# A change to a kernel

A Trainium2 kernel in raw Bass. Each change is traced through the code before it is run; then its result is given, and at the end why.

## The inputs

The reference program's inputs, by name, type and shape:

~~~text
x: float32 [16, 256, 256]
ctx_1024: float32 [16, 256, 256]
fside_BxSxS_0: float32 [16, 256, 256]
mask_Bx1x1xS2_ik0: int32 [16, 1, 1, 256]
mask_Bx16xSxS_bk1: bool [16, 16, 256, 256]
L0_attn_Wq: float32 [256, 256]
L0_attn_Wk: float32 [256, 256]
L0_attn_Wv: float32 [256, 256]
L0_attn_Wo: float32 [256, 256]
L0_xattn_Wq: float32 [256, 256]
L0_xattn_bq: float32 [256]
L0_xattn_Wk: float32 [256, 256]
L0_xattn_bk: float32 [256]
L0_xattn_Wv: float32 [256, 256]
L0_xattn_bv: float32 [256]
L0_xattn_Wo: float32 [256, 256]
L0_xattn_bo: float32 [256]
L0_ffn_w_router: float32 [256, 64]
L0_ffn_b_router: float32 [64]
L0_ffn_we_gate: float32 [64, 256, 128]
L0_ffn_we_up: float32 [64, 256, 128]
L0_ffn_we_down: float32 [64, 128, 256]
L0_ffn_ws_gate: float32 [256, 128]
L0_ffn_ws_up: float32 [256, 128]
L0_ffn_ws_down: float32 [128, 256]
L1_attn_Wq: float32 [256, 256]
L1_attn_bq: float32 [256]
L1_attn_Wk: float32 [256, 256]
L1_attn_bk: float32 [256]
L1_attn_Wv: float32 [256, 256]
L1_attn_bv: float32 [256]
L1_attn_Wo: float32 [256, 256]
L1_attn_bo: float32 [256]
L1_xattn_Wq: float32 [1024, 256]
L1_xattn_bq: float32 [1024]
L1_xattn_Wk: float32 [1024, 256]
L1_xattn_bk: float32 [1024]
L1_xattn_Wgk: float32 [1024, 256]
L1_xattn_bgk: float32 [1024]
L1_xattn_Wv: float32 [1024, 256]
L1_xattn_bv: float32 [1024]
L1_xattn_Wgv: float32 [1024, 256]
L1_xattn_bgv: float32 [1024]
L1_xattn_Wo: float32 [256, 1024]
L1_xattn_bo: float32 [256]
L1_ffn_gate_w: float32 [8, 256]
L1_ffn_w1: float32 [8, 1024, 256]
L1_ffn_w2: float32 [8, 256, 1024]
~~~

## The kernel

This version passes the check below. Parts that the changes do not touch are left out, as marked.

~~~python
from contextlib import ExitStack
import concourse.bass as bass
from concourse import mybir
F32 = mybir.dt.float32
BF16 = mybir.dt.bfloat16
I32 = mybir.dt.int32
U32 = mybir.dt.uint32
ACT = mybir.ActivationFunctionType
ALU = mybir.AluOpType
AX = mybir.AxisListType
P = 128
B, S, D = 16, 256, 256
H = 16
TT = S // P
DC = D // P
TILES = B * TT
LN_EPS = 1e-5
MASKED = -1e9
LOW = -1e30
# ... lines 20 to 25 stand in the diff
        self.causal, self.rope, self.keymask, self.wide = causal, rope, keymask, wide
        self.biased = name != "L0_attn"
        self.inner = H * dk
        self.kt = keys // P
        self.scale = dk ** -0.5
ATTN = {
    "L0_attn": Attn("L0_attn", 16, S, causal=True),
    "L0_xattn": Attn("L0_xattn", 16, S, keymask=True),
    "L1_attn": Attn("L1_attn", 16, S, causal=True, rope=True),
    "L1_xattn": Attn("L1_xattn", 64, 2 * S, wide=True),
}
def tile_pair(x_res, b):
    return x_res[:, bass.ds(b * TT, TT), :]
class KeyValues:
    RING = 4
    def __init__(self, nc, ctx, tag, ins, kv, banks, first, last):
        def sb(name, shape, dt=F32):
            return ctx.enter_context(nc.sbuf_tensor(f"{tag}_{name}", shape, dt))
        self.sems = []
        def sem(name):
            self.sems.append(nc.alloc_semaphore(name=f"{tag}_{name}"))
            return self.sems[-1]
        self.ins, self.kv, self.first, self.last = ins, kv, first, last
        self.k_ps, self.v_ps = banks[0:4], banks[4:8]
        inner = H * 64
        self.wk = sb("wk", [P, DC, inner])
        self.wgk = sb("wgk", [P, DC, inner])
        self.wv = sb("wv", [P, DC, inner])
        self.wgv = sb("wgv", [P, DC, inner])
        self.bk = sb("bk", [P, 8])
        self.bgk = sb("bgk", [P, 8])
        self.bv = sb("bv", [P, inner])
        self.bgv = sb("bgv", [P, inner])
        self.srcT = [sb(f"srcT{i}", [P, DC, S]) for i in range(2)]
        self.gridT = [sb(f"gridT{i}", [P, DC, S]) for i in range(2)]
        self.k_row = sb("k_row", [P, self.RING, 512])
        self.v_row = sb("v_row", [P, self.RING, 512])
        self.loaded = sem("loaded")
        self.src_in = [sem(f"src_in{i}") for i in range(2)]
        self.k_made = sem("k_made")
        self.v_made = sem("v_made")
        self.k_taken = sem("k_taken")
        self.v_taken = sem("v_taken")
        self.k_kept = [sem(f"k_kept{i}") for i in range(self.RING)]
        self.v_kept = [sem(f"v_kept{i}") for i in range(self.RING)]
        self.loads = [(self.wk, "wk"), (self.wgk, "wgk"), (self.wv, "wv"), (self.wgv, "wgv"),
                      (self.bk, "bk"), (self.bgk, "bgk"), (self.bv, "bv"), (self.bgv, "bgv")]
    def over_sequences(self, eng, body):
        with eng.Fori(0, (self.last - self.first) // 2, 1) as pair:
            for u in range(2):
                body(pair * 2 + u, u)
    def sync(self, sp):
        count = self.last - self.first
        def load_sources(i, u):
            seq = slice(i + self.first, i + self.first + 1) if isinstance(i, int) else bass.ds(i + self.first, 1)
            for dst, key in ((self.srcT, "srcT"), (self.gridT, "gridT")):
                sp.dma_start(dst[u][:, :, :], self.ins[key][seq, :, :].rearrange("b (c p) s -> p (b c) s", p=P)).then_inc(self.src_in[u], 16)
        for i in range(2):
            load_sources(i, i)
        for dst, key in self.loads:
            sp.dma_start(dst[:], self.ins[key]).then_inc(self.loaded, 16)
        def body(i, u):
            for g in range(8):
                r = g % self.RING
                out = self.kv[bass.ds(i + self.first, 1), :, :, :]
                sp.wait_ge(self.k_taken, i * 8 + g + 1 + self.RING)
                sp.dma_start(out[:, g, :, :].rearrange("b p n -> p (b n)"), self.k_row[:, r, :]).then_inc(self.k_kept[r], 16)
                sp.wait_ge(self.v_taken, i * 8 + g + 1 + self.RING)
                sp.dma_start(out[:, 8 + g, :, :].rearrange("b p n -> p (b n)"), self.v_row[:, r, :]).then_inc(self.v_kept[r], 16)
        with sp.Fori(0, count // 2 - 1, 1) as pair:
            for u in range(2):
                body(pair * 2 + u, u)
                sp.wait_ge(self.v_made, (pair * 2 + u) * 8 + 8)
                load_sources(pair * 2 + u + 2, u)
        for i in range(count - 2, count):
            for g in range(8):
                r = g % self.RING
                sp.wait_ge(self.k_taken, i * 8 + g + 1 + self.RING)
                sp.dma_start(self.kv[i + self.first, g, :, :], self.k_row[:, r, :]).then_inc(self.k_kept[r], 16)
                sp.wait_ge(self.v_taken, i * 8 + g + 1 + self.RING)
# ... lines 106 to 158 left out
def wide_attention_phase(nc, c, x_res, ident, ins, kv):
    n_ = c.name
    PAIRS, NS = H // 2, H
    with ExitStack() as ctx:
# ... lines 163 to 165 left out
        def sem(name):
            own_sems.append(nc.alloc_semaphore(name=f"{n_}_{name}"))
            return own_sems[-1]
# ... lines 169 to 233 left out
        with nc.Block() as block:
            @block.sync
            def _(sp):
                def load(b, u):
                    seq = slice(b, b + 1) if isinstance(b, int) else bass.ds(b, 1)
# ... lines 239 to 250 left out
            def _(pool):
                def load_mask(b, s):
                    if exists(b):
                        seq = slice(b, b + 1) if isinstance(b, int) else bass.ds(b, 1)
# ... lines 255 to 284 left out
            def _(dve):
# ... lines 286 to 288 left out
                def statistics(b):
                    if exists(b):
                        for t in range(TT):
                            dve.bn_stats(stats[:, t, :], x_res[:, bass.ds(b * TT + t, 1), :])
# ... lines 293 to 296 left out
                def normalise(b):
                    if exists(b):
                        dve.wait_ge(rstd_ready, b + 1)
                        for t in range(TT):
                            e = dve.tensor_scalar(z[:, t, :], x_res[:, bass.ds(b * TT + t, 1), :], mv[:, t, 0:1], rstd[:, t:t + 1], ALU.subtract, ALU.mult)
# ... lines 302 to 465 left out
def narrow_attention_phase(nc, c, x_res, ident, ins, clear):
# ... lines 467 to 469 left out
    with ExitStack() as ctx:
# ... lines 471 to 473 left out
        def sem(name):
            own_sems.append(nc.alloc_semaphore(name=f"{n}_{name}"))
            return own_sems[-1]
# ... lines 477 to 581 left out
        with nc.Block() as block:
            @block.sync
            def _(sp):
                for dst, key in loads:
                    sp.dma_start(dst[:], ins[key]).then_inc(loaded, 16)
                if c.keymask:
                    def load_src(b, u):
                        seq = ins["srcT"][b:b + 1, :, :] if isinstance(b, int) else ins["srcT"][bass.ds(b, 1), :, :]
# ... lines 590 to 596 left out
                if clear:
                    dst, cleared = clear
                    for i in range(dst.shape[0] // (P * CLEAR)):
                        sp.dma_start(dst[i * P * CLEAR:(i + 1) * P * CLEAR, :].rearrange("(p r) d -> p r d", r=CLEAR),
                                     x_res[:, TILES:TILES + 1, :].to_broadcast([P, CLEAR, D])).then_inc(cleared, 16)
            @block.gpsimd
            def _(pool):
# ... lines 604 to 626 left out
                def key_bias(b):
                    if exists(b):
                        pool.wait_ge(a_ready[K2B % 2], made(b - 2, K2B))
                        seq = slice(b, b + 1) if isinstance(b, int) else bass.ds(b, 1)
# ... lines 631 to 683 left out
            def _(dve):
# ... lines 685 to 688 left out
                def statistics(b):
                    if exists(b):
                        for t in range(TT):
                            dve.bn_stats(stats[:, t, :], x_res[:, bass.ds(b * TT + t, 1), :])
# ... lines 693 to 696 left out
                def normalise(b, u):
                    if exists(b):
                        dve.wait_ge(rstd_ready, b + 1)
                        for t in range(TT):
                            e = dve.tensor_scalar(z[u][:, t, :], x_res[:, bass.ds(b * TT + t, 1), :], mv[:, t, 0:1], rstd[:, t:t + 1], ALU.subtract, ALU.mult)
# ... lines 702 to 975 left out
def expert_phase(nc, layer, x_res, ident, ins, xs, ys, xs_clear, kv_task):
# ... lines 977 to 979 left out
    K = 8 if moe0 else 2
# ... lines 981 to 989 left out
    with ExitStack() as ctx:
# ... lines 991 to 993 left out
        def sem(name):
            own_sems.append(nc.alloc_semaphore(name=f"{n}_{name}"))
            return own_sems[-1]
        bank = [ctx.enter_context(nc.psum_tensor(f"{n}_bank{i}", [P, 512], F32)) for i in range(8)]
        t_ps, y_ps, h_ps = bank[0:2], bank[2:4], bank[4:8]
        slots = sb("slots", [P, TILES, K], U32)
        share = sb("share", [P, TILES, K])
        block_expert = sb("block_expert", [1, PB], U32)
        with ExitStack() as rctx:
            def rb(name, shape, dt=F32):
                return rctx.enter_context(nc.sbuf_tensor(f"{n}_{name}", shape, dt))
            z_all = rb("z_all", [P, TILES, D])
            gate = rb("gate", [P, TILES, E])
            place = rb("place", [P, TILES, E])
            spot = rb("spot", [P, TILES, E])
            top_slots = rb("top_slots", [P, TILES, 8])
# ... lines 1010 to 1018 left out
            gsum = rb("gsum", [P, TILES])
            match = rb("match", [P, TILES, E])
# ... lines 1021 to 1078 left out
            with nc.Block() as block:
# ... lines 1080 to 1110 left out
                def _(dve):
# ... lines 1112 to 1119 left out
                    def statistics(seq):
                        for t in range(TT):
                            dve.bn_stats(stats[:, t, :], x_res[:, bass.ds(seq * TT + t, 1), :])
# ... lines 1123 to 1126 left out
                    def normalise(seq, u):
                        dve.wait_ge(z_kept, seq + 1)
                        dve.wait_ge(rstd_ready, seq + 1)
                        for t in range(TT):
                            e = dve.tensor_scalar(z[u][:, t, :], x_res[:, bass.ds(seq * TT + t, 1), :], mv[:, t, 0:1], rstd[:, t:t + 1], ALU.subtract, ALU.mult)
# ... lines 1132 to 1144 left out
                    def choose(b, sc):
                        gates = gate[:, bass.ds(b * TT, TT), :]
# ... lines 1147 to 1186 left out
                    def number(b):
# ... lines 1188 to 1191 left out
                        dve.tensor_tensor(place[:, bass.ds(b * TT, TT), :], before_me[:, :, :], chosen[:, :, :], ALU.mult)
# ... lines 1193 to 1204 left out
                            number(b)
                @block.scalar
                def _(act):
                    def scores(b, u):
                        act.wait_ge(t_ready, b + 1)
                        act.activation(tile_pair(z_all, b), z[u][:, :, :], ACT.Copy).then_inc(z_kept, 1)
                        act.activation(zT[:, :, :], t_ps[0][:, :].rearrange("p (c q) -> p c q", q=S), ACT.Copy).then_inc(t_act, 1)
                        act.wait_ge(sc_used, b + 1)
                        act.wait_ge(l_ready, b + 1)
                        act.activation(sc2[u][:, :, :], h_ps[u][:, 0:TT * E].rearrange("p (t e) -> p t e", e=E), ACT.Sigmoid if moe0 else ACT.Copy).then_inc(sc_ready, 1)
                    def shared_gate(b):
                        act.wait_ge(s_hidden, b + 1)
                        act.wait_ge(s_formed, b + 1)
                        act.activation(s_gate[:, :], h_ps[3][:, 0:S], ACT.Silu)
                        act.activation(s_up[:, :], h_ps[3][:, S:2 * S], ACT.Copy).then_inc(s_gated, 1)
                    def shared_take(b):
                        act.wait_ge(s_down, b + 2)
                        act.wait_ge(s_added, b + 1)
                        act.activation(s_y[:, :, :], y_ps[0][:, :].rearrange("p (t d) -> p t d", d=D), ACT.Copy).then_inc(s_taken, 1)
                    def step(b, u, last):
                        if moe0:
                            shared_gate(b)
                        if not last:
                            scores(b + 1, 1 - u)
                        if moe0:
                            shared_take(b)
                    scores(0, 0)
                    with act.Fori(0, B // 2 - 1, 1) as pair:
                        for u in range(2):
                            step(pair * 2 + u, u, False)
                    step(B - 2, 0, False)
                    step(B - 1, 1, True)
                @block.tensor
                def _(pe):
                    pe.wait_ge(loaded, 16 * len(rloads))
                    def logits(b, u):
                        pe.wait_ge(z_ready, b + 1)
                        pe.wait_ge(t_act, b + 1)
                        for cc in range(DC):
                            for t in range(TT):
                                e = pe.transpose(t_ps[0][:, cc * S + t * P:cc * S + (t + 1) * P], z[u][:, t, cc * P:(cc + 1) * P], ident[:, :])
                        e.then_inc(t_ready, 1)
                        pe.wait_ge(t_act, b + 2)
                        pe.wait_ge(sc_used, b + 1)
                        for t in range(TT):
                            for cc in range(DC):
                                e = pe.matmul(h_ps[u][:, t * E:(t + 1) * E], zT[:, cc, t * P:(t + 1) * P], wr[:, cc, :], start=cc == 0, stop=cc == DC - 1)
                        e.then_inc(l_ready, 1)
                        if moe0:
                            pe.wait_ge(s_gated, b + 1)
                            for h in range(2):
                                for cc in range(DC):
                                    e = pe.matmul(h_ps[3][:, h * S:(h + 1) * S], ws1[:, cc, h * P:(h + 1) * P], zT[:, cc, :], start=cc == 0, stop=cc == DC - 1)
                            e.then_inc(s_hidden, 1)
                    def shared_down(b):
                        if moe0:
                            pe.wait_ge(s_formed, b + 2)
                            pe.wait_ge(s_taken, b + 1)
                            for t in range(TT):
                                e = pe.matmul(y_ps[0][:, t * D:(t + 1) * D], s_hid[:, t * P:(t + 1) * P], ws2[:, :], start=True, stop=True)
                            e.then_inc(s_down, 1)
                    def ranks(b):
                        pe.wait_ge(chosen_ready, b + 1)
                        flat = chosen[:, :, :].rearrange("p t e -> p (t e)")
                        out = h_ps[2]
                        pe.matmul(out[:, 0:TT * E], earlier[:, :], flat, start=True, stop=False, skip_group_check=True)
                        pe.matmul(out[:, E:TT * E], ones[:, :], flat[:, 0:E], start=False, stop=True, skip_group_check=True)
                        for t in range(TT):
                            e = pe.matmul(out[:, TT * E:(TT + 1) * E], ones[:, :], flat[:, t * E:(t + 1) * E], start=t == 0, stop=t == TT - 1, skip_group_check=True)
                        e.then_inc(rank_ready, 1)
                    logits(0, 0)
                    with pe.Fori(0, B // 2 - 1, 1) as pair:
                        for u in range(2):
                            logits(pair * 2 + u + 1, 1 - u)
                            ranks(pair * 2 + u)
                            shared_down(pair * 2 + u)
                    logits(B - 1, 1)
                    for b in (B - 2, B - 1):
                        ranks(b)
                        shared_down(b)
            owner_ready = sem("p_owner_ready")
            owner_ps = sem("p_owner_ps")
            slots_ready = sem("p_slots_ready")
            scattered = sem("p_scattered")
            e_done = sem("p_e_done")
            routing.close()
            keys = None
            if kv_task:
                keys = KeyValues(nc, rctx, "kv0", kv_task[0], kv_task[1], bank, 0, B // 2)
                own_sems.extend(keys.sems)
            owner_taken = sem("p_owner_taken")
            with nc.Block() as block:
                @block.sync
                def _(sp):
                    if keys:
                        keys.sync(sp)
                @block.scalar
                def _(act):
                    if not moe0:
                        act.activation(gate[:, :, :], gate[:, :, :], ACT.Exp).then_inc(e_done, 1)
                    if keys:
                        keys.scalar(act)
                @block.tensor
                def _(pe):
                    pe.wait_ge(owner_ready, 1)
                    for i in range(2):
                        e = pe.matmul(h_ps[3][0:1, i * P:(i + 1) * P], owner[:, i:i + 1], ident[:, :], start=True, stop=True, skip_group_check=True)
                    e.then_inc(owner_ps, 1)
                    if keys:
                        pe.wait_ge(owner_taken, 1)
                        keys.tensor(pe)
                @block.gpsimd
                def _(pool):
                    pool.wait_ge(slots_ready, 1)
# ... lines 1319 to 1324 stand in the diff
                def _(dve):
                    dve.tensor_tensor(full[:, :, :], base[:, :, None].to_broadcast([P, E, 16]), level[:, None, :].to_broadcast([P, E, 16]), ALU.is_gt)
                    dve.drain()
                    dve.tensor_reduce(blocks[:, :], full[:, :, :], AX.X, ALU.add)
                    dve.drain()
                    src, width, i = blocks, 1, 0
                    while width < E:
                        dve.tensor_copy(upto[i][:, 0:width], src[:, 0:width])
                        dve.tensor_tensor(upto[i][:, width:E], src[:, width:E], src[:, 0:E - width], ALU.add)
                        dve.drain()
                        src, width, i = upto[i], 2 * width, 1 - i
                    ends = src
                    dve.tensor_tensor(first_row[:, :], ends[:, :], blocks[:, :], ALU.subtract)
                    dve.tensor_tensor(begun[:, :, :], ends[:, None, :].to_broadcast([P, 2, E]), block_no[:, :, None].to_broadcast([P, 2, E]), ALU.is_le)
                    dve.drain()
                    dve.tensor_scalar(first_row[:, :], first_row[:, :], float(RB), None, ALU.mult)
                    dve.tensor_reduce(owner[:, :], begun[:, :, :], AX.X, ALU.add)
                    dve.drain()
                    dve.tensor_scalar(owner[:, :], owner[:, :], float(E - 1), None, ALU.min).then_inc(owner_ready, 1)
                    dve.wait_ge(owner_ps, 1)
                    dve.tensor_copy(block_expert[0:1, :], h_ps[3][0:1, 0:PB]).then_inc(owner_taken, 1)
                    dve.tensor_tensor(spot[:, :, :], place[:, :, :], first_row[:, None, :].to_broadcast([P, TILES, E]), ALU.add)
                    dve.drain()
                    dve.scalar_tensor_tensor(place[:, :, :], place[:, :, :], 0.0, spot[:, :, :], ALU.is_gt, ALU.mult)
                    dve.drain()
                    for tile in range(TILES):
                        dve.max(top_slots[:, tile, :], place[:, tile, :])
                    dve.drain()
                    dve.tensor_scalar(slots[:, :, :], top_slots[:, :, 0:K], -1.0, None, ALU.add).then_inc(slots_ready, 1)
                    if keys:
                        keys.vector(dve)
                    if not moe0:
                        dve.wait_ge(e_done, 1)
                        dve.tensor_reduce(gsum[:, :], gate[:, :, :], AX.X, ALU.add)
                        dve.drain()
                        dve.reciprocal(gsum[:, :], gsum[:, :])
                        dve.drain()
                        dve.tensor_tensor(gate[:, :, :], gate[:, :, :], gsum[:, :, None].to_broadcast([P, TILES, E]), ALU.mult)
                    for k in range(K):
                        dve.drain()
                        dve.tensor_tensor(match[:, :, :], place[:, :, :], top_slots[:, :, k:k + 1].to_broadcast([P, TILES, E]), ALU.is_equal)
                        dve.drain()
                        dve.tensor_tensor(match[:, :, :], match[:, :, :], gate[:, :, :], ALU.mult)
                        dve.drain()
                        dve.tensor_reduce(share[:, :, k], match[:, :, :], AX.X, ALU.add)
                    dve.drain()
        w1 = [sb(f"w1_{i}", [P, DC, W1]) for i in range(U)]
        w2 = [sb(f"w2_{i}", [P, NF, D]) for i in range(U)]
        xin = [sb(f"xin{i}", [P, TT, D]) for i in range(U)]
        xT = [sb(f"xT{i}", [P, DC, RB]) for i in range(2)]
        hid = [sb(f"hid{i}", [P, NF, RB]) for i in range(2)]
        sg = [sb(f"sg{i}", [P, RB]) for i in range(2)] if moe0 else None
        yo = [sb(f"yo{i}", [P, TT, D]) for i in range(U)]
        x_in = [sem(f"x_in{i}") for i in range(U)]
        w1_in = [sem(f"w1_in{i}") for i in range(U)]
        w2_in = [sem(f"w2_in{i}") for i in range(U)]
        y_out = [sem(f"y_out{i}") for i in range(U)]
        turned = sem("turned")
        xT_ready = sem("xT_ready")
        h_ready = sem("h_ready")
        sg_ready = sem("sg_ready")
        hid_ready = sem("hid_ready")
        y_ready = sem("y_ready")
        yo_ready = sem("yo_ready")
        TURNED0, XT0, H0, HID0, Y0, YO0 = U, 2, HP * U, HP * 2, U, 2
        GROUPS = NB // U
        def number_of(g, c):
            return g * U + c
        def round_of(g, c):
            return g + c // U
        def exists(g, c):
            return not isinstance(g, int) or 0 <= g * U + c < NB
        def rows_of(rows, g, c):
            if isinstance(g, int):
                return rows[number_of(g, c) * RB:(number_of(g, c) + 1) * RB, :].rearrange("(p t) d -> p t d", t=TT)
            groups = rows[(c // U + 1) * U * RB:, :].rearrange("(g r) d -> g r d", r=U * RB)
            return groups[bass.ds(g - 1, 1), (c % U) * RB:(c % U + 1) * RB, :].rearrange("g (p t) d -> p (g t) d", t=TT)
        def expert(eng, g, c):
            return eng.value_load(block_expert[0:1, bass.ds(number_of(g, c), 1)], min_val=0, max_val=E - 1)
        def over_blocks(eng, body):
            for c in range(U):
                body(0, c)
# ... lines 1407 to 1412 left out
        with nc.Block() as block:
            @block.sync
            def _(sp):
                def load_x(g, c):
                    if exists(g, c):
                        sp.wait_ge(turned, number_of(g, c) + 1)
                        sp.dma_start(xin[c % U][:, :, :], rows_of(xs, g, c)).then_inc(x_in[c % U], 16)
                def load_w2(g, c):
                    if exists(g, c):
                        ex = expert(sp, g, c)
                        sp.wait_ge(y_ready, number_of(g, c) + 1)
                        sp.dma_start(w2[c % U][:, :, :], ins["w2"][bass.ds(ex, 1), :, :].rearrange("e p (f d) -> p (e f) d", d=D)).then_inc(w2_in[c % U], 16)
# ... lines 1425 to 1437 left out
            def _(pool):
                def load_w1(g, c):
                    if exists(g, c):
                        ex = expert(pool, g, c)
                        pool.wait_ge(h_ready, number_of(g, c) * HP + HP)
                        pool.dma_start(w1[c % U][:, :, :], ins["w1"][bass.ds(ex, 1), :, :].rearrange("e p (c f) -> p (e c) f", c=DC)).then_inc(w1_in[c % U], 16)
# ... lines 1444 to 1548 left out
        order = [(2 * pair + t, k) for pair in range(TILES // 2) for k in range(K) for t in range(2)]
# ... lines 1550 to 1553 left out
        with nc.Block() as block:
# ... lines 1555 to 1567 left out
            def _(pool):
                for i, (tile, k) in enumerate(order):
                    if i >= NG:
                        pool.wait_ge(b_used, i - NG + 1)
                    pool.indirect_dma_start(back[:, i % NG, :], None, ys, bass.IndirectOffsetOnAxis(ap=slots[:, tile, k:k + 1], axis=0)).then_inc(b_in[i % NG], 16)
# ... lines 1573 to 1585 left out
def build(nc, ins, out, stages=STAGES):
    with ExitStack() as ctx:
        x_res = ctx.enter_context(nc.sbuf_tensor("x_res", [P, TILES + 2 * TT, D], F32))
# ... lines 1589 to 1592 left out
        with nc.Block() as block:
            @block.sync
            def _(sp):
                sp.dma_start(ident[:, :], ins["ident"]).then_inc(x_in, 16)
                sp.dma_start(x_res[:, 0:TILES, :], ins["x"].rearrange("b (t p) d -> p (b t) d", p=P)).then_inc(x_in, 16)
                sp.wait_ge(x_in, 32)
            @block.gpsimd
            def _(pool):
                pool.memset(x_res[:, TILES:, :], 0.0).then_inc(pad_set, 1)
                pool.wait_ge(pad_set, 1)
        rows = max(PLAN_BLOCKS.values()) * S
        xs = nc.dram_tensor("xs", (rows, D), F32).ap()
# ... lines 1605 to 1611 left out
        for name in phases[:stages]:
            part = inputs_of(name)
            if name in ATTN:
                if ATTN[name].wide:
                    wide_attention_phase(nc, ATTN[name], x_res, ident, part, kv)
                else:
                    narrow_attention_phase(nc, ATTN[name], x_res, ident, part, (xs, cleared) if name == phases[0] else None)
            else:
                expert_phase(nc, name, x_res, ident, part, xs[0:PLAN_BLOCKS[name] * S, :], ys[0:PLAN_BLOCKS[name] * S, :], (cleared, 16 * clears),
                             (inputs_of("L1_xattn"), kv) if name == "L0_ffn" else None)
        with nc.Block() as block:
            @block.sync
            def _(sp):
                sp.dma_start(out.rearrange("b (t p) d -> p (b t) d", p=P), x_res[:, 0:TILES, :]).then_inc(x_out, 16)
                sp.wait_ge(x_out, 16)
def layout(inputs):
# ... lines 1628 to 1682 left out
    gate_up = np.concatenate([g["L0_ffn_we_gate"], g["L0_ffn_we_up"]], axis=2)
    shared_gate_up = np.concatenate([g["L0_ffn_ws_gate"], g["L0_ffn_ws_up"]], axis=1)
# ... lines 1685 to 1710 left out
~~~

## The check

Each version is built for the chip and then run in the instruction-level simulator with its race detector on. The run must end, and the outputs must be finite and agree with the reference within bounds. A version can fail by a data race, a semaphore race, a deadlock, NaN or inf, wrong values, a read of memory that it has not written, or a refusal by the build. The simulator fills memory that was never written with NaN and refuses most reads of bytes that still belong to an earlier tile.

## Change 1, to the kernel above

~~~diff
--- before.py
+++ after.py
@@ -20,6 +20,7 @@
 STAGES = 6
 PLAN_BLOCKS = {"L0_ffn": 192, "L1_ffn": 40}
 CLEAR = 16
+IN_FLIGHT = 8
 class Attn:
     def __init__(self, name, dk, keys, causal=False, rope=False, keymask=False, wide=False):
         self.name, self.dk, self.keys = name, dk, keys
@@ -1319,6 +1320,8 @@
                     pool.wait_ge(xs_clear[0], xs_clear[1])
                     for tile in range(TILES):
                         for k in range(K):
+                            if tile * K + k >= IN_FLIGHT:
+                                pool.wait_ge(scattered, 16 * (tile * K + k - IN_FLIGHT + 1))
                             pool.indirect_dma_start(xs, bass.IndirectOffsetOnAxis(ap=slots[:, tile, k:k + 1], axis=0), z_all[:, tile, :], None).then_inc(scattered, 16)
                     pool.wait_ge(scattered, 16 * TILES * K)
                 @block.vector
~~~

### Trace

1. Hunks in order.
 - Hunk 1 adds the module constant `IN_FLIGHT = 8`. It touches no buffer.
 - Hunk 2 is in the second routing block of `expert_phase`, on the gpsimd queue, inside `for tile` / `for k`. From trip 8 on, it puts `pool.wait_ge(scattered, 16 * (tile * K + k - IN_FLIGHT + 1))` before each scatter. It touches the semaphore `scattered` only; the operands of `indirect_dma_start` stay the same.

2. Names and legality. `IN_FLIGHT` is defined at module level before any call, and the printed code does not rebind it. `K = 8 if moe0 else 2`, `TILES = B * TT = 32`. `tile * K + k` is a Python integer, so each wait has a static value. `wait_ge` by `pool` on this semaphore already exists in the closing `pool.wait_ge(scattered, 16 * TILES * K)`, so the instruction form is not new.

3. Numbers, with n = `tile * K + k`.
 - L0, K=8: n runs 0..255. Trips 0..7 issue without a wait.
 - n=8 (tile 1, k 0) waits for 16; n=9 waits for 32.
 - n=128 (tile 16, k 0) waits for 16·121 = 1936.
 - n=255 waits for 16·248 = 3968, and the closing wait is 4096.
 - L1, K=2: n runs 0..63. n=8 (tile 4, k 0) waits for 16, n=63 waits for 896, and the close is 1024.

4. Can a wait hang? At trip n, scatters 0..n-1 have been issued, so the semaphore will reach 16n, and the threshold is 16(n-7). At n=8 that is 128 available against 16 wanted; at n=255, 4080 against 3968. Every scatter waited on was issued earlier on the same queue. The gates in front, `pool.wait_ge(slots_ready, 1)` and the `xs_clear` wait, are unchanged. DVE raises `slots_ready` before `keys.vector(dve)` and nothing printed on DVE waits for `scattered`, so no cycle forms.

5. Do the added waits expose any data? Each scatter reads `z_all[:, tile, :]` and `slots[:, tile, k:k + 1]` and writes rows of `xs`. No source buffer is reused per trip; there is no ring of eight. The set of scatters is the same, and the closing wait for the full 16·TILES·K still covers them all before the block ends. A wait that is met early therefore harms no bytes, and values and NaN are not at risk.

6. Is each added wait itself well defined? All scatters carry `.then_inc(scattered, 16)` on one semaphore. At n=8, eight DMAs are in flight, numbers 0 to 7, and any of them may raise it. The threshold 16 is meant to say that scatter 0 is complete. On the Trainium skill's DMA page, a DMA's 16 is made of separate +1 writes from engines that finish independently, and where two DMAs in flight share a semaphore, a wait for 16·(k+1) can pass before DMA k has landed because a later DMA supplies part of the count. It prescribes one semaphore per in-flight slot.

7. Could queue order close that suspicion? All the scatters are issued by `pool`, so they are issued in order. The same DMA page denies completion order: nothing orders DMAs across the 16 engines, and placing two on one queue is no substitute for a completion wait. So at n=8 the 16 can be, for example, fifteen increments of scatter 0 and one of scatter 1. No printed line orders scatter 1's increments after the wait. Different increments can meet it, and the same holds at n=128 and n=255 with eight outstanding each time.

8. How do other shared counts in the printed code differ? `loaded` is waited on only at `16 * len(rloads)`, the total; `x_in` at 32 is the total of two; `scattered` originally only at its total. A total can be met by one set of increments only. Where a wait falls mid-stream with DMAs outstanding, the printed code uses a ring of semaphores: `k_kept[r]`, `x_in[c % U]`, and `b_in[i % NG]` in the gather that resembles this loop. The added wait is the mid-stream kind on a single semaphore.

9. Weighing. Deadlock is closed by the count in step 4, and data harm by the unchanged final wait. What remains is the ambiguous wait, first met at tile 1, k 0 of `L0_ffn`, present on every schedule as an unordered increment against a wait. The forecast is a semaphore race on `scattered`. The remaining doubt is whether the detector treats scatters from one queue as ordered, or accepts a wait that protects no data.

Verdict before the run: it fails with a semaphore race (chance of passing: 14 in 100).

### Result

The version failed with a semaphore race.

~~~text
SemaphoreRace: Pool (I-7718) waits for semaphore $126 L0_ffn_p_scattered >= 16, which can be met by Pool (I-7694) (incremented it to 16) and also by Pool (I-7715) (incremented it to 128): on hardware the wait may pass after either.
~~~

## Trying a fix

Steps 6 and 7 found it: I-7694 is scatter 0, reaching 16, and I-7715 fits scatter 7, reaching 128 = 16·8, both in flight at the wait for 16. The repair needs one semaphore per in-flight slot; no other printed wait has the slip.

~~~diff
--- before.py
+++ after.py
@@ -1287,5 +1287,5 @@
             owner_ps = sem("p_owner_ps")
             slots_ready = sem("p_slots_ready")
-            scattered = sem("p_scattered")
+            scattered = [sem(f"p_scattered{i}") for i in range(IN_FLIGHT)]
             e_done = sem("p_e_done")
             routing.close()
@@ -1321,8 +1321,10 @@
                     for tile in range(TILES):
                         for k in range(K):
-                            if tile * K + k >= IN_FLIGHT:
-                                pool.wait_ge(scattered, 16 * (tile * K + k - IN_FLIGHT + 1))
-                            pool.indirect_dma_start(xs, bass.IndirectOffsetOnAxis(ap=slots[:, tile, k:k + 1], axis=0), z_all[:, tile, :], None).then_inc(scattered, 16)
-                    pool.wait_ge(scattered, 16 * TILES * K)
+                            n_th = tile * K + k
+                            if n_th >= IN_FLIGHT:
+                                pool.wait_ge(scattered[n_th % IN_FLIGHT], 16 * (n_th // IN_FLIGHT))
+                            pool.indirect_dma_start(xs, bass.IndirectOffsetOnAxis(ap=slots[:, tile, k:k + 1], axis=0), z_all[:, tile, :], None).then_inc(scattered[n_th % IN_FLIGHT], 16)
+                    for i in range(IN_FLIGHT):
+                        pool.wait_ge(scattered[i], 16 * TILES * K // IN_FLIGHT)
                 @block.vector
                 def _(dve):
~~~

Before scatter n, its slot's semaphore has exactly n // 8 scatters issued on it, so the threshold 16·(n // 8) is their total, and the next increment follows the wait. The closing waits are 512 per slot in `L0_ffn` and 128 in `L1_ffn`, again totals. Seven more semaphores per expert phase are the new risk; number $126 leaves room under 256. A left-out use of `scattered` as a single semaphore would break the build, which is unlikely. Chance of passing: 92 in 100.

The patched version passed the check.

The run confirms that one semaphore per slot clears the race and that nothing else then fails; the patched version was not run on a chip. The patch cures the fault: trip n now waits for scatter n - 8 itself, as the change meant, with at most eight scatters outstanding. It gives up seven semaphores per expert phase. That "number $126 leaves room under 256" was a guess at left-out allocations, which the build bore out.

## Why change 1 failed

For a wait for at least a count of DMA increments, an increment that it did not count must be ordered after the wait or after the counted increments. The Trainium skill's DMA page gives unfinished DMAs no such order by being on one queue, so where a wait leaves some of them uncounted and nothing orders their increments after the wait or after the counted ones, give each in-flight slot its own semaphore. Before the change, `scattered` was waited on once, at its total, which leaves no increment uncounted.

By the code, a chip's data would not be harmed by the early pass: no source is overwritten between trips, and the failing version still ends with a wait for the full count. Not run on a chip.

The trace in hindsight. The forecast was right, and steps 6 and 7 decided it. The recounts hold: 1936 at n=128, 3968 at n=255, 896 at n=63 in L1, and 4080 available against 3968.

Step 7 illustrates the race with fifteen increments of one scatter and one of another. The message instead names whole increments by two instructions, which is the same fault at a coarser grain.

Step 8 speaks for printed lines; other waits on `loaded` are left out, and so are the waits on the rings `k_kept`, `x_in` and `b_in` that it names, of which only the increments are printed. The result settles step 9's doubt: the checker neither treats Pool's scatters as ordered nor excuses a wait that guards no bytes. The patched version follows the ring of semaphores that step 8 pointed to.

To carry over. When a change throttles DMAs with a wait part-way through a stream, check whether the threshold equals everything issued so far on that semaphore; if more is outstanding, and nothing orders the uncounted increments after the wait or after the counted ones, give each in-flight slot its own semaphore.
